# A change to a kernel

A Trainium2 kernel in raw Bass. Each change is traced through the code before it is run; then its result is given, and at the end why.

## The inputs

From the reference program:

~~~python
kernel_name = 'mk_rec_standalone_d1_rec_r8_2739f8'
_drawn_inputs = setup_inputs
def setup_inputs(seed: int=0):
    np.random.seed(seed)
    _w = jnp.asarray
    def _rec_inputs():
        import jax
        import jax.numpy as jnp
        _rk = jax.random.key(seed)
        r_diag_idx = jax.random.randint(jax.random.fold_in(_rk, 1), (2048, 32, 8), 0, 12500, jnp.int32)
        r_proc_idx = jax.random.randint(jax.random.fold_in(_rk, 2), (2048, 32, 8), 0, 12500, jnp.int32)
        return (r_diag_idx, r_proc_idx)
    r_diag_idx, r_proc_idx = _rec_inputs()
    def _L0_rec_setup():
        import jax, jax.numpy as jnp
        import numpy as np
        def _pool(embedding, idx):
            e = embedding[idx]
            return e.mean(axis=2).sum(axis=1)
        def _lstm(x, W_ih, W_hh, b_ih, b_hh):
            H = W_hh.shape[1]
            gx = x @ W_ih.T + (b_ih + b_hh)
            def step(carry, gx_t):
                h, c = carry
                gates = gx_t + h @ W_hh.T
                i, f, g, o = jnp.split(gates, 4)
                i, f, o = (jax.nn.sigmoid(i), jax.nn.sigmoid(f), jax.nn.sigmoid(o))
                g = jnp.tanh(g)
                c = f * c + i * g
                h = o * jnp.tanh(c)
                return ((h, c), h)
            h0 = jnp.zeros((H,), x.dtype)
            c0 = jnp.zeros((H,), x.dtype)
            _, hs = jax.lax.scan(step, (h0, c0), gx)
            return hs
        key = jax.random.key(seed)
        ks = jax.random.split(key, 12)
        T, A, B = (1024, 32, 8)
        V, D = (12500, 128)
        H1, H2, C = (512, 256, 100)
        s = 0.05
        return {'diag_idx': jax.random.randint(ks[0], (T, A, B), 0, V), 'proc_idx': jax.random.randint(ks[1], (T, A, B), 0, V), 'embedding': jax.random.normal(ks[2], (V, D), jnp.float32) * s, 'W_ih': jax.random.normal(ks[3], (4 * H1, 2 * D), jnp.float32) * s, 'W_hh': jax.random.normal(ks[4], (4 * H1, H1), jnp.float32) * s, 'b_ih': jax.random.normal(ks[5], (4 * H1,), jnp.float32) * s, 'b_hh': jax.random.normal(ks[6], (4 * H1,), jnp.float32) * s, 'W1': jax.random.normal(ks[7], (H2, H1), jnp.float32) * s, 'b1': jax.random.normal(ks[8], (H2,), jnp.float32) * s, 'W_out': jax.random.normal(ks[9], (C, H2), jnp.float32) * s, 'b_out': jax.random.normal(ks[10], (C,), jnp.float32) * s}
    _L0_rec_all = _L0_rec_setup()
    _L0_rec_in = {k: v for k, v in _L0_rec_all.items() if k in ('embedding', 'W_ih', 'W_hh', 'b_ih', 'b_hh', 'W1', 'b1', 'W_out', 'b_out')}
    del _L0_rec_all
    return {'r_diag_idx': r_diag_idx, 'r_proc_idx': r_proc_idx, 'L0_rec_embedding': _L0_rec_in['embedding'], 'L0_rec_W_ih': _L0_rec_in['W_ih'], 'L0_rec_W_hh': _L0_rec_in['W_hh'], 'L0_rec_b_ih': _L0_rec_in['b_ih'], 'L0_rec_b_hh': _L0_rec_in['b_hh'], 'L0_rec_W1': _L0_rec_in['W1'], 'L0_rec_b1': _L0_rec_in['b1'], 'L0_rec_W_out': _L0_rec_in['W_out'], 'L0_rec_b_out': _L0_rec_in['b_out']}
def setup_inputs(seed=0):
    import zlib
    import numpy as np
    out = dict(_drawn_inputs(seed))
    spreads = {}
    factors = {}
    for name, (base, spread) in spreads.items():
        noise = np.random.default_rng([zlib.crc32(name.encode()), seed]).standard_normal(out[name].shape)
        drawn = base * np.exp(spread * noise) if base else spread * noise
        out[name] = jnp.asarray(drawn.astype(out[name].dtype))
    for name, factor in factors.items():
        out[name] = (out[name] * factor).astype(out[name].dtype)
    return out
~~~

## The kernel

This version passes the check below. Parts that the changes do not touch are left out, as marked.

~~~python
from contextlib import ExitStack
import concourse.bass as bass
from concourse import mybir
ALU = mybir.AluOpType
ACT = mybir.ActivationFunctionType
AX = mybir.AxisListType
F32 = mybir.dt.float32
BF16 = mybir.dt.bfloat16
I32 = mybir.dt.int32
I16 = mybir.dt.int16
P = 128
T = 2048
V, D = 12500, 128
# ... lines 14 to 16 left out
ROWS = 2 * T
LO = 128
HI = -(-V // LO)
BLOCK = 128
BLOCKS = ROWS // BLOCK
UNIT = 8
UNITS = BLOCK // UNIT
CODE = LO + HI
# ... lines 25 to 30 stand in the diff
NJ = H // P
CH = 32
L = T // CH
WARM = 52
TOL = 2.0 ** -19
H2 = 256
C = 100
# ... lines 38 to 43 stand in the diff
    with ctx:
        def sb(name, shape, dt):
            return ctx.enter_context(nc.sbuf_tensor(name, shape, dt))
        def sem(name):
            return ctx.enter_context(nc.semaphore(name))
        tparts = sb("tparts", [P, 3 * HI * D], BF16)
        counts = sb("counts", [P, 2 * HI * BLOCK], BF16)
        codes = sb("codes", [P, 2 * UNIT * HALVES * CODE], BF16)
        whh = sb("whh", [P, KH * G4], F32)
        wih_sb = sb("wih", [P, 2 * G4], F32)
        bias3 = sb("bias3", [P, G4], BF16)
# ... lines 55 to 57 left out
        ramp = sb("ramp", [P, LO], I16)
        ramp32 = counts[:, 0:2 * LO].bitcast(I32)
        ident = sb("ident", [P, P], F32)
        shift = sb("shift", [P, P], F32)
        biassel = sb("biassel", [P, CH], BF16)
# ... lines 63 to 69 stand in the diff
        def tpart(n, k):
            return tparts_v[:, k * THI:(k + 1) * THI, n, :]
        def cnt(buf):
            return counts[:, buf * HI * BLOCK:(buf + 1) * HI * BLOCK].rearrange("p (h r) -> p h r", r=BLOCK)
        UC = UNIT * HALVES
        def lo_codes(buf):
            at = buf * UC * CODE
            return codes[:, at:at + UC * LO].rearrange("p (c v) -> p c v", v=LO)
        def hi_codes(buf):
# ... lines 79 to 89 stand in the diff
        wih = wih_sb[:, :].rearrange("p (k n) -> p k n", k=2)
        hs = counts[:, 0:2 * KH * T].bitcast(F32).rearrange("p (k c l) -> p k c l", k=KH, c=CH)
        hs_flat = counts[:, 0:2 * KH * T].bitcast(F32).rearrange("p (k t) -> p k t", k=KH)
        rest = tparts[:, :].bitcast(F32)
        taken = [0]
        def carve(n):
            taken[0] += n
            return rest[:, taken[0] - n:taken[0]]
        def tile(name, n):
            return sb(name, [P, n], F32)[:, :]
        gc = tile("gc", 2 * P)
# ... lines 101 to 109 stand in the diff
        agree_row = carve(1)
        redo = carve(1).bitcast(I32)
        w1_sb = carve(KH * H2).rearrange("p (k n) -> p k n", k=KH)
        wo_sb = carve(2 * C).rearrange("p (k n) -> p k n", k=2)
        b1_sb = carve(2)
# ... lines 115 to 117 left out
        whh_v = whh[:, :].rearrange("p (k n) -> p k n", k=KH)
        ps = ctx.enter_context(nc.psum_tensor("ps", [P, 8, 512], F32))
        X_BANK = 4
        T_BANK = 6
        S_BANK = 7
# ... lines 123 to 128 stand in the diff
            return lambda rows, s: ps[rows, 2 * par + s, 0:(3 * P if s == 0 else P)]
        EVERY = slice(0, P)
        raw_in = [sem(f"raw_in{i}") for i in range(2)]
# ... lines 132 to 135 left out
        x_full = sem("x_full")
        x_out = sem("x_out")
        x_half = sem("x_half")
# ... lines 139 to 145 stand in the diff
        rest1_done, rest2_done = sem("rest1_done"), sem("rest2_done")
        ones_set, ident_set, shift_set, biassel_set = (sem(x) for x in ("ones_set", "ident_set", "shift_set",
                                                                         "biassel_set"))
        ramp_ready = sem("ramp_ready")
        blank = sem("blank")
        whh_in, wih_in, bias_in, head_in = sem("whh_in"), sem("wih_in"), sem("bias_in"), sem("head_in")
        bias_zero = sem("bias_zero")
        biassel_zero = sem("biassel_zero")
        bias_split, bias_rest, bias3_zero = sem("bias_split"), sem("bias_rest"), sem("bias3_zero")
        warm_c_zero = sem("warm_c_zero")
        seam1 = sem("seam1")
        seam1_set = sem("seam1_set")
        seam2 = sem("seam2")
        compare = sem("compare")
        compare_step = sem("compare_step")
# ... lines 161 to 177 stand in the diff
                self.terms = sem(name + "_terms")
                self.c = sem(name + "_c")
                self.h = sem(name + "_h")
                self.turned = sem(name + "_turned")
                self.hT = sem(name + "_hT")
                self.kept = sem(name + "_kept")
        warm = Run("warm", False)
# ... lines 185 to 191 left out
        def _(sp):
# ... lines 193 to 196 left out
            full = table[0:(HI - 1) * LO, :].rearrange("(h l) d -> l h d", l=LO)
            for k in range(TCHUNKS):
                if k == 1:
                    sp.wait_ge(bias_zero, 1)
                    for q in range(3):
                        sp.dma_start(bias[32 * q:32 * q + 1, :], b_ih).then_inc(bias_in, 16)
                        sp.dma_start(bias[32 * q + 1:32 * q + 2, :], b_hh).then_inc(bias_in, 16)
                if k < TCHUNKS - 1:
                    sp.dma_start(stage(k).rearrange("p (h d) -> p h d", d=D),
                                 full[:, k * THI:(k + 1) * THI, :]).then_inc(table_in[k], 16)
                else:
                    sp.dma_start(stage(k)[:, 0:(THI - 1) * D].rearrange("p (h d) -> p h d", d=D),
                                 full[:, k * THI:HI - 1, :]).then_inc(table_in[k], 16)
# ... lines 210 to 246 stand in the diff
                with redo_needed(sp, 1):
                    with sp.Fori(1, CH - 1) as n:
                        sp.wait_ge(again.full[1], n * L)
                        run(again, n * L)
                sp.nop()
            sp.wait_ge(x_full, BLOCKS)
            sp.dma_start(w1_sb, w1.rearrange("p (k n) -> p k n", k=KH)).then_inc(head_in, 16)
# ... lines 254 to 262 left out
        def _(pe):
            def histogram(b, u, first_block=False):
# ... lines 265 to 268 left out
                for r in range(UNIT):
                    at = HI * (r % 4)
                    for half in range(HALVES):
                        col = r * HALVES + half
                        mm = nc.tensor.matmul(ps[:, 2 * (u % 2) + r // 4, at:at + HI], lo[:, col, :], hi[:, col, :],
                                              start=(half == 0), stop=(half == HALVES - 1))
                mm.then_inc(counts_full, 1)
            def pool_slice(b, par, u, of, table_waits=False):
                if u == 0:
                    pe.wait_ge(counts_out, b * UNITS + UNITS)
                c = cnt(par)
                for hi in range(HI * u // of, HI * (u + 1) // of):
                    if table_waits and (hi % THI == 0 or hi == HI * u // of):
                        pe.wait_ge(low_done, hi // THI + 1)
                    mm = nc.tensor.matmul(ps[:, X_BANK + par, 0:3 * D], c[:, hi, :], parts(hi),
# ... lines 284 to 293 stand in the diff
                s, c0, n = seg
                for j in range(NJ):
                    nc.tensor.matmul(place(quad(j), s), biassel[:, :],
                                     bias3[:, j * 512 + c0:j * 512 + c0 + n], start=True, stop=False)
            def x_part(place, seg, x, ks=(0, 1)):
# ... lines 299 to 313 stand in the diff
                pe.wait_ge(r.h, s + 1)
                nc.tensor.transpose(hT_ps, h_now, ident[:, :]).then_inc(r.turned, 1)
# ... lines 316 to 421 stand in the diff
            with redo_needed(pe, 0):
                pe.wait_ge(restarted, 1)
                run(again, 0, 0, lambda: None)
                vote(1)
                pe.wait_ge(again.kept, L + 2)
# ... lines 427 to 444 left out
            def head(n):
                pe.wait_ge(h1_ready, 2 * n + 2)
                for t in range(4):
# ... lines 448 to 452 left out
                    for m in range(2):
                        mm = nc.tensor.matmul(o, h1[n % 2][:, m, P * t:P * t + P], wo_sb[:, m, :],
                                              start=False, stop=(m == 1))
                    mm.then_inc(y_full, 1)
            hidden(0)
            for n in range(4):
                if n < 3:
                    hidden(n + 1)
# ... lines 461 to 476 stand in the diff
                nc.scalar.activation(cnt(par)[:, :, g * UNIT:(g + 1) * UNIT].rearrange("p h (b r) -> p h b r", b=2),
                                     at, ACT.Copy).then_inc(counts_out, 1)
            def x_rows_out(b, par):
                act.wait_ge(x_full, b + 1)
                nc.scalar.activation(xparts[:, par, :], ps[:, X_BANK + par, 0:3 * D], ACT.Copy,
                                     scale=1.0 / MEAN_OVER).then_inc(x_out, 1)
# ... lines 483 to 545 stand in the diff
                        s = base + 2 * i + par
                        act_gif(r, s, later(par))
                        act_o(r, s, later(par))
# ... lines 549 to 557 left out
            for n in range(4):
                if n >= 2:
                    act.wait_ge(y_full, 4 * (n - 1))
                for m in range(2):
                    q = 2 * n + m
                    act.wait_ge(h1_full, q + 1)
                    nc.scalar.activation(h1[n % 2][:, m, :], ps[:, q % 4, :], ACT.Relu,
                                         bias=b1_sb[:, m:m + 1]).then_inc(h1_ready, 1)
        @block.vector
        def _(dve):
            nc.vector.memset(biassel[:, :], 0.0).then_inc(biassel_zero, 1)
            dve.wait_ge(biassel_zero, 1)
            for q in range(3):
                last = nc.vector.memset(biassel[32 * q:32 * q + 2, :], 1.0)
# ... lines 572 to 575 left out
            def decode(b, buf):
                dve.wait_ge(raw_in[buf], 16 * b + 16)
                low16 = raw[:, buf, :].bitcast(I16).rearrange("p (c e) -> p c e", e=2)[:, :, 0:1]\
                    .to_broadcast([P, BLOCK * HALVES, 2])
                nc.vector.tensor_scalar(lo2[:, :, :], low16, LO - 1, None, ALU.bitwise_and).then_inc(decoded, 1)
                nc.vector.tensor_scalar(hi2[:, :, :], low16, 7, None, ALU.logical_shift_right).then_inc(decoded, 1)
            def one_hot(codes_v, n, pairs, u):
# ... lines 583 to 588 stand in the diff
                dve.wait_ge(r.terms, s + 1)
                nc.vector.tensor_tensor(c_now, products[:, 0:P], products[:, P:2 * P], ALU.add).then_inc(r.c, 1)
            def dve_h(r, s):
                dve.wait_ge(r.o, s + 1)
                dve.wait_ge(r.tc, s + 1)
                nc.vector.tensor_tensor(h_now, sig_o, tanh_c, ALU.mult).then_inc(r.h, 1)
# ... lines 595 to 599 left out
            def body(b, buf, turn, steps=True, first=False):
                if not first:
                    dve.wait_ge(codes_ready, b * UNITS)
                decode(turn, buf)
                dve.wait_ge(decoded, 2 * b + 2)
                for u in range(UNITS):
                    if not (first and u < 2):
                        dve.wait_ge(counts_full, b * UNITS + u - 1)
                    one_hot(lo_codes(u % 2), LO, lo2, u)
# ... lines 609 to 616 stand in the diff
            nc.vector.memset(bias3[96:128, :], 0.0).then_inc(bias3_zero, 1)
            body(0, 0, 0, steps=False, first=True)
            body(1, 1, 0, steps=False)
            body(2, 0, 1, steps=False)
            dve.wait_ge(warm_c_zero, 1)
# ... lines 622 to 627 stand in the diff
                with dve.Fori(0, L // 2) as i:
                    for par in range(2):
                        s = base + 2 * i + par
# ... lines 631 to 643 stand in the diff
                nc.vector.tensor_scalar(agree, sq, TOL * TOL, None, ALU.is_le).then_inc(compare_step, 1)
# ... lines 645 to 660 stand in the diff
                    with dve.Fori(1, CH - 1) as n:
                        dve.wait_ge(again.kept, n * L + 2)
                        dve.wait_ge(seam2, n + 2)
                        from_seam(restarted)
                        run(again, n * L)
                dve.nop()
            for y in range(T // P):
                dve.wait_ge(y_full, y + 1)
# ... lines 669 to 676 stand in the diff
            nc.gpsimd.memset(ones[:, :], 1.0).then_inc(ones_set, 1)
            pool.wait_ge(blank, 2)
            nc.gpsimd.affine_select(out=ident[:, :], in_=ident[:, :], compare_op=ALU.not_equal, fill=1.0,
                                    base=0, pattern=[[-1, P]], channel_multiplier=1).then_inc(ident_set, 1)
            nc.gpsimd.affine_select(out=shift[:, :], in_=shift[:, :], compare_op=ALU.not_equal, fill=1.0,
                                    base=1, pattern=[[-1, P]], channel_multiplier=1).then_inc(blank, 1)
            pool.wait_ge(blank, 3)
            nc.gpsimd.memset(shift[:, :].rearrange("p (j c) -> p j c", c=CH)[:, :, 0:1], 0.0).then_inc(shift_set, 1)
# ... lines 685 to 698 stand in the diff
                nc.gpsimd.tensor_tensor(mid, mid, low, ALU.add).then_inc(x_half, 1)
                pool.wait_ge(x_half, b + 1)
                nc.gpsimd.tensor_tensor(top, top, mid, ALU.add).then_inc(x_summed, 1)
            with pool.Fori(0, BLOCKS // 2) as i:
                for par in range(2):
                    sum_parts(2 * i + par, par)
            def keep(r, l, par):
# ... lines 706 to 766 left out
~~~

## The check

Each version is built for the chip and then run in the instruction-level simulator with its race detector on. The run must end, and the outputs must be finite and agree with the reference within bounds. A version can fail by a data race, a semaphore race, a deadlock, NaN or inf, wrong values, a read of memory that it has not written, or a refusal by the build. The simulator fills memory that was never written with NaN and refuses most reads of bytes that still belong to an earlier tile.

## Change 1, to the kernel above

~~~diff
--- before.py
+++ after.py
@@ -25,6 +25,7 @@
 TCHUNKS = 7
 THI = HI // TCHUNKS
 STAGED = 4
+GXBUFS = 4
 H = 512
 G4 = 4 * H
 KH = H // P
@@ -38,6 +39,9 @@
 FIRST = L - WARM
 WARM_BLOCKS = WARM // 2
 HALF = UNITS // 2
+FIRST_STEPS = 3
+WARM_END = FIRST_STEPS + WARM_BLOCKS
+SPLIT_AT = [[7 * (k // 2) + at[k % 2] for k in range(TCHUNKS)] for at in ((-2, 0), (1, 4), (6, 9))]
 GIF, OUTG = (0, 0, 384), (1, 384, 128)
 def lstm_kernel(nc, raw_idx, table, w_ih, w_hh, b_ih, b_hh, w1, b1, w_out, b_out, out):
     ctx = ExitStack()
@@ -63,7 +67,7 @@
         ones = sb("ones", [P, P], F32)
         xparts = sb("xparts", [P, 2, 3 * D], F32)
         xT_new = sb("xT_new", [P, 2, BLOCK], F32)
-        xT_old = sb("xT_old", [P, 2, BLOCK], F32)
+        gx_new = sb("gx_new", [P, 2, 4 * P], F32)
         tparts_v = tparts[:, :].rearrange("p (h n d) -> p h n d", n=3, d=D)
         def parts(hi):
             return tparts[:, hi * 3 * D:(hi + 1) * 3 * D]
@@ -79,11 +83,12 @@
             at = buf * UC * CODE + UC * LO
             return codes[:, at:at + UC * HI].rearrange("p (c v) -> p c v", v=HI)
         SW = THI * D
-        late_stage = counts[:, HI * BLOCK:HI * BLOCK + 2 * (TCHUNKS - STAGED) * SW].bitcast(F32)
+        first_stage = counts[:, HI * BLOCK:HI * BLOCK + 2 * (TCHUNKS - STAGED) * SW].bitcast(F32)
         def stage(k):
-            if k < STAGED:
-                return whh[:, k * SW:(k + 1) * SW]
-            return late_stage[:, (k - STAGED) * SW:(k - STAGED + 1) * SW]
+            if k < TCHUNKS - STAGED:
+                return first_stage[:, k * SW:(k + 1) * SW]
+            k -= TCHUNKS - STAGED
+            return whh[:, k * SW:(k + 1) * SW]
         def stage_v(k):
             return stage(k).rearrange("p (h d) -> p h d", d=D)
         bias = wih_sb[:, 0:G4]
@@ -101,9 +106,11 @@
         sig_if = tile("sig_if", 2 * P)
         products = tile("products", 2 * P)
         tanh_g, c_now = gc[:, 0:P], gc[:, P:2 * P]
-        sig_o, tanh_c, h_now = (tile(name, P) for name in ("sig_o", "tanh_c", "h_now"))
+        tanh_c = products[:, 0:P]
+        sig_o, h_now = (tile(name, P) for name in ("sig_o", "h_now"))
         hT = [tile(f"hT{i}", P) for i in range(2)]
-        start = tile("start", 2 * P)
+        start = carve(2 * P)
+        gx_old = carve(GXBUFS * 4 * P).rearrange("p (m n) -> p m n", m=GXBUFS)
         diff = carve(2 * P)
         sq = carve(2 * P)
         agree = carve(2 * P)
@@ -123,6 +130,8 @@
         def xT_ps(par):
             return ps[:, T_BANK, par * BLOCK:(par + 1) * BLOCK]
         hT_ps = ps[:, T_BANK, 2 * P:3 * P]
+        seam_ps = ps[:, T_BANK, 2 * P:4 * P]
+        votes_ps = ps[0:1, S_BANK, 0:1]
         def early(par):
             return lambda rows, s: ps[rows, S_BANK, 0:3 * P] if s == 0 else ps[rows, X_BANK + par, 3 * P:4 * P]
         def later(par):
@@ -139,7 +148,9 @@
         x_summed = sem("x_summed")
         xT_full = sem("xT_full")
         xT_out = sem("xT_out")
-        xT_kept = [sem(f"xT_kept{i}") for i in range(2)]
+        gx_full = sem("gx_full")
+        gx_out = sem("gx_out")
+        gx_kept = [sem(f"gx_kept{i}") for i in range(2)]
         table_in = [sem(f"table_in{k}") for k in range(TCHUNKS)]
         tail_zero = sem("tail_zero")
         top_done, mid_done, low_done = sem("top_done"), sem("mid_done"), sem("low_done")
@@ -161,17 +172,19 @@
         agree_sum = sem("agree_sum")
         redo_set = sem("redo_set")
         restarted = sem("restarted")
+        start_kept = sem("start_kept")
         h1_full = sem("h1_full")
         h1_ready = sem("h1_ready")
         y_full = sem("y_full")
         y_out = sem("y_out")
         stored = sem("stored")
-        x_dram = nc.dram_tensor("x_dram", (BLOCKS, P, BLOCK), F32, kind="Internal").ap()
+        gx_dram = nc.dram_tensor("gx_dram", (L, P, 4 * P), F32, kind="Internal").ap()
         class Run:
             def __init__(self, name, keep):
                 self.keep = keep
-                self.x_in = [sem(f"{name}_x_in{i}") for i in range(2)]
+                self.x_in = [sem(f"{name}_x_in{i}") for i in range(GXBUFS)]
                 self.full = [sem(f"{name}_full{s}") for s in range(2)]
+                self.gates = self.full if keep else [sem(f"{name}_gates{s}") for s in range(2)]
                 self.gif = sem(name + "_gif")
                 self.tc = sem(name + "_tc")
                 self.o = sem(name + "_o")
@@ -210,37 +223,42 @@
                     sp.wait_ge(tail_zero, 1)
                     sp.dma_start(stage(k)[0:V - (HI - 1) * LO, (THI - 1) * D:THI * D],
                                  table[(HI - 1) * LO:V, :]).then_inc(table_in[k], 16)
-            sp.wait_ge(bias_split, 3)
-            sp.dma_start(wih_sb[:, :], w_ih).then_inc(wih_in, 16)
-            sp.wait_ge(low_done, STAGED)
-            sp.dma_start(whh[:, :], w_hh).then_inc(whh_in, 16)
             def next_raw(b, buf):
                 sp.wait_ge(decoded, 2 * b + 2)
                 load_raw(b + 2, buf)
-            def keep_x(b, par, slot):
-                sp.wait_ge(xT_out, b + 1)
-                sp.dma_start(x_dram[slot], xT_new[:, par, :]).then_inc(xT_kept[par], 16)
+            def keep_gx(s, buf, step):
+                sp.wait_ge(gx_out, 2 * s + 2)
+                sp.dma_start(gx_dram[step], gx_new[:, buf, :]).then_inc(gx_kept[buf], 16)
             for b in range(3):
                 next_raw(b, b % 2)
-                if b == 2:
-                    keep_x(0, 0, FIRST // 2)
-            with sp.Fori(0, WARM_BLOCKS // 2 - 1) as i:
+                if b == 1:
+                    sp.wait_ge(low_done, TCHUNKS)
+                    sp.dma_start(whh[:, :], w_hh).then_inc(whh_in, 16)
+                    sp.wait_ge(bias_split, 3)
+                    sp.dma_start(wih_sb[:, :], w_ih).then_inc(wih_in, 16)
+            with sp.Fori(0, WARM_BLOCKS // 2) as i:
                 for e in range(2):
                     next_raw(2 * i + e + 3, 1 - e)
-                    keep_x(2 * i + e + 1, 1 - e, 2 * i + e + 1 + FIRST // 2)
-            for b in range(WARM_BLOCKS + 1, BLOCKS + 2):
-                if b + 2 < BLOCKS:
-                    next_raw(b, b % 2)
-                keep_x(b - 2, b % 2, (b - 2 + FIRST // 2) % (BLOCKS))
+                    for half in range(2):
+                        s = 2 * (2 * i + e) + half
+                        keep_gx(s, half, s + FIRST)
+            for b in range(WARM_BLOCKS, BLOCKS):
+                if b + 5 < BLOCKS:
+                    next_raw(b + 3, (b + 3) % 2)
+                for half in range(2):
+                    keep_gx(2 * b + half, half, 2 * (b - WARM_BLOCKS) + half)
+            def load_gx(r, step, m):
+                sp.dma_start(gx_old[:, m, :], gx_dram[step]).then_inc(r.x_in[m], 16)
             def run(r, base):
-                for m in range(2):
-                    sp.dma_start(xT_old[:, m, :], x_dram[m]).then_inc(r.x_in[m], 16)
-                with sp.Fori(1, L // 4) as i:
-                    for m in range(2):
-                        sp.wait_ge(r.full[1], base + 4 * i + 2 * m - 2)
-                        sp.dma_start(xT_old[:, m, :], x_dram[2 * i + m]).then_inc(r.x_in[m], 16)
-            for par in range(2):
-                sp.wait_ge(xT_kept[par], 16 * (BLOCKS // 2))
+                for m in range(GXBUFS):
+                    load_gx(r, m, m)
+                with sp.Fori(1, L // GXBUFS) as i:
+                    for m in range(GXBUFS):
+                        sp.wait_ge(r.full[1], base + GXBUFS * i + m - (GXBUFS - 1))
+                        load_gx(r, GXBUFS * i + m, m)
+            sp.wait_ge(x_full, BLOCKS)
+            for buf in range(2):
+                sp.wait_ge(gx_kept[buf], 16 * BLOCKS)
             run(main, 0)
             with redo_needed(sp, 0):
                 run(again, 0)
@@ -284,10 +302,6 @@
                                           start=(hi == 0), stop=(hi == HI - 1))
                 if u == of - 1:
                     mm.then_inc(x_full, 1)
-            def turn(b, par):
-                pe.wait_ge(x_summed, b + 1)
-                nc.tensor.transpose(ps[:, XT_BANK, par * BLOCK:(par + 1) * BLOCK], xparts[:, par, 0:D],
-                                    ident[:, :]).then_inc(xT_full, 1)
             def quad(j):
                 return slice(CH * j, CH * j + CH)
             def bias_part(place, seg):
@@ -299,15 +313,17 @@
                 s, c0, n = seg
                 for k in ks:
                     for j in range(NJ):
-                        nc.tensor.matmul(place(quad(j), s), x[:, CH * k:CH * k + CH],
-                                         wih[:, k, j * 512 + c0:j * 512 + c0 + n], start=False, stop=False)
+                        mm = nc.tensor.matmul(place(quad(j), s), x[:, CH * k:CH * k + CH],
+                                              wih[:, k, j * 512 + c0:j * 512 + c0 + n],
+                                              start=False, stop=(k == 1))
+                return mm
             def h_part(r, place, seg, par, ks=range(KH)):
                 s, c0, n = seg
                 for k in ks:
                     for j in range(NJ):
                         mm = nc.tensor.matmul(place(quad(j), s), hT[par][:, CH * k:CH * k + CH],
                                               whh_v[:, k, j * 512 + c0:j * 512 + c0 + n],
-                                              start=False, stop=(k == KH - 1))
+                                              start=(k == 0 and not r.keep), stop=(k == KH - 1))
                 if KH - 1 in ks:
                     mm.then_inc(r.full[s], 1)
             def turn_h(r, s):
@@ -316,106 +332,131 @@
             def turn_x(b, par):
                 pe.wait_ge(x_summed, b + 1)
                 nc.tensor.transpose(xT_ps(par), xparts[:, par, 0:D], ident[:, :]).then_inc(xT_full, 1)
-            def beside(u, b, par, last):
+            def gx_gif(par, x, ks):
+                if 0 in ks:
+                    bias_part(early(par), GIF)
+                mm = x_part(early(par), GIF, x, ks)
+                if 1 in ks:
+                    mm.then_inc(gx_full, 1)
+            def gx_o(par, x):
+                bias_part(early(par), OUTG)
+                x_part(early(par), OUTG, x).then_inc(gx_full, 1)
+            def x_of(par, half):
+                return xT_new[:, par, half * 2 * CH:(half + 1) * 2 * CH]
+            def beside(u, b, par, steps):
                 v, half = u % HALF, u // HALF
                 s, place = 2 * b + half, early(1 - par)
-                x = xT_new[:, par, half * 2 * CH:(half + 1) * 2 * CH]
-                x_next = xT_new[:, half ^ par, (1 - half) * 2 * CH:(2 - half) * 2 * CH]
-                if v == 0:
-                    pe.wait_ge(warm.hT, s + 1)
-                if v < KH:
-                    h_part(warm, place, GIF, half, (v,))
-                if v == 4:
+                if steps:
+                    if v == 0:
+                        pe.wait_ge(gx_out, 2 * s + 1)
+                        pe.wait_ge(warm.hT, s + 1)
+                        h_part(warm, place, GIF, half, (0, 1))
+                    if v in (1, 2):
+                        h_part(warm, place, GIF, half, (v + 1,))
+                if v == 3:
                     if half == 0:
                         pe.wait_ge(x_out, b + 2)
+                    elif not steps:
+                        pe.wait_ge(gx_out, 2 * s)
+                    gx_o(1 - par, x_of(par, half))
+                if v == 4 and steps:
+                    pe.wait_ge(gx_out, 2 * s + 2)
+                    h_part(warm, place, OUTG, half)
+                if v == 5:
+                    if steps:
+                        pe.wait_ge(warm.gif, s + 1)
                     else:
-                        pe.wait_ge(warm.o, s)
-                    bias_part(place, OUTG)
-                    x_part(place, OUTG, x)
-                if v == 5:
-                    h_part(warm, place, OUTG, half)
-                if v == 6 and not last:
-                    pe.wait_ge(warm.gif, s + 1)
-                    bias_part(place, GIF)
+                        pe.wait_ge(gx_out, 2 * s + 1)
                     if half == 1:
                         pe.wait_ge(xT_out, b + 2)
-                    x_part(place, GIF, x_next, (0,))
-                if v == 7 and not last:
-                    x_part(place, GIF, x_next, (1,))
-            def body(b, par, table_waits=False, pool=True, turn=True, steps=True, last=False):
+                    gx_gif(1 - par, x_of(half ^ par, 1 - half), (0,))
+                if v == 6:
+                    gx_gif(1 - par, x_of(half ^ par, 1 - half), (1,))
+            def body(b, par, table_waits=False, pool=True, turn=True, x=True, steps=True):
                 for u in range(UNITS):
                     histogram(b, u, first_block=not pool)
-                    if steps and u % HALF == HALF - 1:
+                    if x and steps and u % HALF == HALF - 1:
                         turn_h(warm, 2 * (b - 3) + u // HALF)
                     if pool:
                         pool_slice(b - 1, 1 - par, u, UNITS, table_waits)
-                    if steps:
-                        beside(u, b - 3, 1 - par, last and u // HALF == 1)
+                    if x:
+                        beside(u, b - 3, 1 - par, steps)
                     if turn and u == 2:
+                        if not steps and b == WARM_END:
+                            pe.wait_ge(seam1_set, 1)
                         turn_x(b - 2, par)
-            body(0, 0, pool=False, turn=False, steps=False)
-            pe.wait_ge(ident_set, 1)
-            body(1, 1, table_waits=True, turn=False, steps=False)
-            body(2, 0, steps=False)
+            body(0, 0, pool=False, turn=False, x=False)
+            body(1, 1, table_waits=True, turn=False, x=False)
+            body(2, 0, x=False)
             pe.wait_ge(bias_split, 3)
             pe.wait_ge(bias3_zero, 1)
             pe.wait_ge(biassel_set, 1)
-            bias_part(early(0), GIF)
             pe.wait_ge(wih_in, 16)
             pe.wait_ge(xT_out, 1)
-            x_part(early(0), GIF, xT_new[:, 0, 0:2 * CH])
+            gx_gif(1, x_of(0, 0), (0, 1))
             pe.wait_ge(whh_in, 16)
-            with pe.Fori(0, WARM_BLOCKS // 2 - 1) as i:
+            with pe.Fori(0, WARM_BLOCKS // 2) as i:
                 for e in range(2):
                     body(2 * i + e + 3, 1 - e)
-            for b in range(WARM_BLOCKS + 1, WARM_BLOCKS + 3):
-                body(b, b % 2, last=(b == WARM_BLOCKS + 2))
+            def seam(done):
+                nc.tensor.matmul(seam_ps[:, 0:P], shift[:, :], c_now, start=True, stop=True)
+                nc.tensor.matmul(seam_ps[:, P:2 * P], h_now, shift[:, :], start=True, stop=True).then_inc(done, 1)
+            pe.wait_ge(warm.hT, WARM + 1)
+            pe.wait_ge(shift_set, 1)
+            seam(seam1)
             for b in range(WARM_BLOCKS + 3, BLOCKS):
                 body(b, b % 2, steps=False)
+            def gx(s, seg):
+                par = s // 2 % 2
+                pe.wait_ge(gx_out, 2 * s - 1 if seg is GIF else 2 * s)
+                if seg is GIF:
+                    gx_gif(par, x_of(par, s % 2), (0, 1))
+                else:
+                    gx_o(1 - par, x_of(par, s % 2))
+            s = 2 * (BLOCKS - 3)
             pool_slice(BLOCKS - 1, 1, 0, 2)
             turn_x(BLOCKS - 2, 0)
+            pe.wait_ge(x_out, BLOCKS - 1)
+            gx(s, OUTG)
+            gx(s + 1, GIF)
+            gx(s + 1, OUTG)
             pool_slice(BLOCKS - 1, 1, 1, 2)
+            pe.wait_ge(xT_out, BLOCKS - 1)
+            gx(s + 2, GIF)
+            pe.wait_ge(x_out, BLOCKS)
+            gx(s + 2, OUTG)
+            gx(s + 3, GIF)
             turn_x(BLOCKS - 1, 1)
-            def step(r, s, q, more):
+            gx(s + 3, OUTG)
+            pe.wait_ge(xT_out, BLOCKS)
+            for t in (s + 4, s + 5):
+                gx(t, GIF)
+                gx(t, OUTG)
+            def gx_part(r, place, m, loads):
+                pe.wait_ge(r.x_in[m], loads)
+                for g, c0, n in (GIF, OUTG):
+                    nc.tensor.matmul(place(EVERY, g), ident[:, :], gx_old[:, m, c0:c0 + n], start=True, stop=False)
+            def step(r, s, q, loads):
                 par = q % 2
                 h_part(r, later(par), GIF, par)
                 h_part(r, later(par), OUTG, par)
-                if more is not None:
-                    place = later(1 - par)
-                    n = (q + 1) % 4
-                    x = xT_old[:, n // 2, n % 2 * 2 * CH:(n % 2 + 1) * 2 * CH]
-                    bias_part(place, OUTG)
-                    bias_part(place, GIF)
-                    if n % 2 == 0:
-                        pe.wait_ge(r.x_in[n // 2], more)
-                    x_part(place, OUTG, x)
-                    x_part(place, GIF, x, (0,))
+                if loads is not None:
+                    gx_part(r, later(1 - par), (q + 1) % GXBUFS, loads)
                 turn_h(r, s)
-                if more is not None:
-                    x_part(place, GIF, x, (1,))
-                    pe.wait_ge(r.hT, s + 1)
+                pe.wait_ge(r.hT, s + 1)
             def run(r, base, turns, begin):
-                bias_part(later(0), OUTG)
-                bias_part(later(0), GIF)
-                pe.wait_ge(r.x_in[0], turns + 16)
-                x_part(later(0), OUTG, xT_old[:, 0, 0:2 * CH])
-                x_part(later(0), GIF, xT_old[:, 0, 0:2 * CH])
+                gx_part(r, later(0), 0, turns + 16)
                 begin()
                 with pe.Fori(0, L // 4 - 1) as i:
                     for q in range(4):
                         step(r, base + 4 * i + q, q, turns + 16 * i + (32 if q == 3 else 16))
                 for q in range(4):
                     step(r, base + L - 4 + q, q, turns + 4 * L if q < 3 else None)
-            def seam(done):
-                nc.tensor.matmul(ps[:, S_BANK, 0:P], shift[:, :], c_now, start=True, stop=True)
-                nc.tensor.matmul(ps[:, S_BANK, P:2 * P], h_now, shift[:, :], start=True, stop=True).then_inc(done, 1)
-            pe.wait_ge(shift_set, 1)
-            seam(seam1)
             run(main, 0, 0, lambda: pe.wait_ge(seam1_set, 1))
             def vote(n):
                 seam(seam2)
                 pe.wait_ge(compare, n + 1)
-                nc.tensor.matmul(ps[0:1, S_BANK, 2 * P:2 * P + 1], agree_row, ones[:, 0:1], start=True, stop=True)\
+                nc.tensor.matmul(votes_ps, agree_row, ones[:, 0:1], start=True, stop=True)\
                     .then_inc(agree_sum, 1)
             vote(0)
             pe.wait_ge(main.kept, L + 2)
@@ -461,16 +502,13 @@
                 head(n)
         @block.scalar
         def _(act):
-            def split(step):
-                if step < TCHUNKS:
-                    act.wait_ge(table_in[step], 32 if step == TCHUNKS - 1 else 16)
-                    nc.scalar.activation(tpart(0, step), stage_v(step), ACT.Copy).then_inc(top_done, 1)
-                if 0 <= step - 1 < TCHUNKS:
-                    act.wait_ge(rest1_done, step)
-                    nc.scalar.activation(tpart(1, step - 1), stage_v(step - 1), ACT.Copy).then_inc(mid_done, 1)
-                if 0 <= step - 2 < TCHUNKS:
-                    act.wait_ge(rest2_done, step - 1)
-                    nc.scalar.activation(tpart(2, step - 2), stage_v(step - 2), ACT.Copy).then_inc(low_done, 1)
+            def split(part_n, k):
+                if part_n == 0:
+                    act.wait_ge(table_in[k], 32 if k == TCHUNKS - 1 else 16)
+                else:
+                    act.wait_ge((rest1_done, rest2_done)[part_n - 1], k + 1)
+                nc.scalar.activation(tpart(part_n, k), stage_v(k), ACT.Copy)\
+                    .then_inc((top_done, mid_done, low_done)[part_n], 1)
             def take_counts(b, par, g):
                 act.wait_ge(counts_full, b * UNITS + g + 1)
                 at = ps[:, 2 * (g % 2):2 * (g % 2) + 2, 0:4 * HI].rearrange("p b (r h) -> p h b r", h=HI)
@@ -483,63 +521,97 @@
             def x_turned_out(b, par):
                 act.wait_ge(xT_full, b + 1)
                 nc.scalar.activation(xT_new[:, par, :], xT_ps(par), ACT.Copy).then_inc(xT_out, 1)
+            def gx_gif_out(s, buf, par, kept):
+                if kept is not None:
+                    act.wait_ge(gx_kept[buf], kept)
+                act.wait_ge(gx_full, 2 * s + 1)
+                nc.scalar.activation(gx_new[:, buf, 0:3 * P], early(par)(EVERY, 0), ACT.Copy).then_inc(gx_out, 1)
+            def gx_o_out(s, buf, par):
+                act.wait_ge(gx_full, 2 * s + 2)
+                nc.scalar.activation(gx_new[:, buf, 3 * P:4 * P], early(par)(EVERY, 1), ACT.Copy).then_inc(gx_out, 1)
             def act_gif(r, s, place):
-                act.wait_ge(r.full[0], s + 1)
+                act.wait_ge(r.gates[0], s + 1)
                 nc.scalar.activation(sig_if, place(EVERY, 0)[:, P:3 * P], ACT.Sigmoid)
                 nc.scalar.activation(tanh_g, place(EVERY, 0)[:, 0:P], ACT.Tanh).then_inc(r.gif, 1)
             def act_o(r, s, place):
-                act.wait_ge(r.full[1], s + 1)
+                act.wait_ge(r.gates[1], s + 1)
                 nc.scalar.activation(sig_o, place(EVERY, 1), ACT.Sigmoid).then_inc(r.o, 1)
             def act_c(r, s):
                 act.wait_ge(r.c, s + 1)
                 nc.scalar.activation(tanh_c, c_now, ACT.Tanh).then_inc(r.tc, 1)
-            def body(b, par, turn=True, steps=True, stored=None, parts=False):
+            def body(b, par, turn=True, x=True, steps=True, splits=None):
                 if turn:
                     x_rows_out(b - 2, par)
                 for u in range(UNITS):
-                    if parts and u % 2 == 0:
-                        split(u // 2)
                     take_counts(b, par, u)
+                    if splits is not None:
+                        splits(b * UNITS + u)
                     if turn and u == 3:
-                        if stored is not None:
-                            act.wait_ge(xT_kept[par], stored)
                         x_turned_out(b - 2, par)
-                    if steps:
-                        s = 2 * (b - 3) + u // HALF
-                        if u % HALF == 3:
-                            act_gif(warm, s, early(par))
-                        if u % HALF == 5:
+                    if x:
+                        v, half = u % HALF, u // HALF
+                        s = 2 * (b - 3) + half
+                        if v == 3:
+                            if steps:
+                                act_gif(warm, s, early(par))
+                            gx_o_out(s, half, par)
+                        if steps and v == 4:
                             act_c(warm, s)
+                        if steps and v == 5:
                             act_o(warm, s, early(par))
-                        if u % HALF == 7:
-                            act.wait_ge(warm.turned, s + 1)
-                            nc.scalar.activation(hT[1 - u // HALF], hT_ps, ACT.Copy).then_inc(warm.hT, 1)
+                        if v == 6:
+                            first = half == 0 and b is FIRST_STEPS
+                            gx_gif_out(s + 1, 1 - half, par, None if first else 16 * (b - 3 + half))
+                        if v == 7:
+                            if steps:
+                                act.wait_ge(warm.turned, s + 1)
+                                nc.scalar.activation(hT[1 - half], hT_ps, ACT.Copy).then_inc(warm.hT, 1)
             act.wait_ge(ones_set, 1)
             nc.scalar.activation(xparts[:, 0, 0:1], ones[:, 0:1], ACT.Sigmoid)
             nc.scalar.activation(hT[0], ones[:, :], ACT.Copy, scale=0.0).then_inc(warm.hT, 1)
-            act.wait_ge(bias_in, 16 * 6)
-            nc.scalar.activation(bias3[0:96, :], bias[0:96, :], ACT.Copy).then_inc(bias_split, 1)
-            act.wait_ge(bias_rest, 1)
-            nc.scalar.activation(bias3[32:64, :], bias[32:64, :], ACT.Copy)
-            nc.scalar.activation(bias3[64:96, :], bias[64:96, :], ACT.Copy).then_inc(bias_split, 1)
-            act.wait_ge(bias_rest, 2)
-            nc.scalar.activation(bias3[64:96, :], bias[64:96, :], ACT.Copy).then_inc(bias_split, 1)
-            body(0, 0, turn=False, steps=False, parts=True)
-            split(UNITS // 2)
-            act.wait_ge(low_done, TCHUNKS)
-            body(1, 1, turn=False, steps=False)
-            body(2, 0, steps=False)
-            body(3, 1)
+            def split_biases():
+                act.wait_ge(bias_in, 16 * 6)
+                nc.scalar.activation(bias3[0:96, :], bias[0:96, :], ACT.Copy).then_inc(bias_split, 1)
+                act.wait_ge(bias_rest, 1)
+                nc.scalar.activation(bias3[32:64, :], bias[32:64, :], ACT.Copy)
+                nc.scalar.activation(bias3[64:96, :], bias[64:96, :], ACT.Copy).then_inc(bias_split, 1)
+                act.wait_ge(bias_rest, 2)
+                nc.scalar.activation(bias3[64:96, :], bias[64:96, :], ACT.Copy).then_inc(bias_split, 1)
+            def splits(unit):
+                for k in range(TCHUNKS):
+                    for part_n in range(3):
+                        if unit == SPLIT_AT[part_n][k]:
+                            split(part_n, k)
+            split(0, 0)
+            body(0, 0, turn=False, x=False, splits=splits)
+            act.wait_ge(low_done, TCHUNKS - STAGED)
+            body(1, 1, turn=False, x=False, splits=splits)
+            split_biases()
+            body(2, 0, x=False)
+            gx_gif_out(0, 0, 1, None)
+            body(FIRST_STEPS, 1)
             with act.Fori(0, WARM_BLOCKS // 2 - 1) as i:
                 for e in range(2):
-                    body(2 * i + e + 4, e, stored=16 * i + 16)
-            body(WARM_BLOCKS + 2, 0, stored=8 * WARM_BLOCKS)
+                    body(2 * i + e + 4, e)
+            body(WARM_BLOCKS + 2, 0)
             for b in range(WARM_BLOCKS + 3, BLOCKS):
-                body(b, b % 2, steps=False, stored=16 * ((b - 2) // 2))
-            for par in range(2):
-                x_rows_out(BLOCKS - 2 + par, par)
-                act.wait_ge(xT_kept[par], 16 * (BLOCKS // 2 - 1))
-                x_turned_out(BLOCKS - 2 + par, par)
+                body(b, b % 2, steps=False)
+            def gx_out_of(s, seg):
+                if seg is GIF:
+                    gx_gif_out(s, s % 2, 0, 16 * (s // 2))
+                else:
+                    gx_o_out(s, s % 2, 1 - s // 2 % 2)
+            s = 2 * (BLOCKS - 3)
+            x_rows_out(BLOCKS - 2, 0)
+            x_turned_out(BLOCKS - 2, 0)
+            for t, seg in ((s, OUTG), (s + 1, GIF), (s + 1, OUTG)):
+                gx_out_of(t, seg)
+            x_rows_out(BLOCKS - 1, 1)
+            for t, seg in ((s + 2, GIF), (s + 2, OUTG), (s + 3, GIF)):
+                gx_out_of(t, seg)
+            x_turned_out(BLOCKS - 1, 1)
+            for t, seg in ((s + 3, OUTG), (s + 4, GIF), (s + 4, OUTG), (s + 5, GIF), (s + 5, OUTG)):
+                gx_out_of(t, seg)
             def run(r, base):
                 with act.Fori(0, L // 2) as i:
                     for par in range(2):
@@ -583,6 +655,11 @@
                 c = pairs[:, UC * u:UC * u + UC, :].unsqueeze(2).to_broadcast([P, UC, n // 2, 2])
                 r = ramp[:, 0:n].rearrange("p (v e) -> p v e", e=2).unsqueeze(1).to_broadcast([P, UC, n // 2, 2])
                 return nc.vector.tensor_tensor(codes_v.rearrange("p c (v e) -> p c v e", e=2), c, r, ALU.is_equal)
+            def add_gx(r, s, par, buf, seg):
+                g, c0, n = seg
+                dve.wait_ge(r.full[g], s + 1)
+                at = early(par)(EVERY, g)
+                nc.vector.tensor_tensor(at, at, gx_new[:, buf, c0:c0 + n], ALU.add).then_inc(r.gates[g], 1)
             def dve_c(r, s):
                 dve.wait_ge(r.gif, s + 1)
                 nc.vector.tensor_tensor(products, sig_if, gc, ALU.mult).then_inc(r.terms, 1)
@@ -609,8 +686,12 @@
                     one_hot(hi_codes(u % 2), HI, hi2, u).then_inc(codes_ready, 1)
                     if steps:
                         s = 2 * (b - 3) + u // HALF
+                        if u % HALF == 4:
+                            add_gx(warm, s, buf, u // HALF, GIF)
+                        if u % HALF == 5:
+                            dve_c(warm, s)
                         if u % HALF == 6:
-                            dve_c(warm, s)
+                            add_gx(warm, s, buf, u // HALF, OUTG)
                         if u % HALF == 7:
                             dve_h(warm, s)
             nc.vector.memset(c_now, 0.0).then_inc(warm_c_zero, 1)
@@ -622,6 +703,11 @@
             with dve.Fori(0, WARM_BLOCKS // 2) as i:
                 for e in range(2):
                     body(2 * i + e + 3, 1 - e, i + 1 + e)
+            def from_seam(done):
+                nc.vector.tensor_copy(c_now, seam_ps[:, 0:P])
+                nc.vector.tensor_copy(hT[0], seam_ps[:, P:2 * P]).then_inc(done, 1)
+            dve.wait_ge(seam1, 1)
+            from_seam(seam1_set)
             for b in range(WARM_BLOCKS + 3, BLOCKS):
                 body(b, b % 2, b // 2, steps=False)
             def run(r, base):
@@ -631,13 +717,14 @@
                         dve_c(r, s)
                         dve_h(r, s)
                         dve_hT(r, s, par)
-            def from_seam(done):
-                nc.vector.tensor_copy(c_now, ps[:, S_BANK, 0:P])
-                nc.vector.tensor_copy(hT[0], ps[:, S_BANK, P:2 * P])
-                nc.vector.tensor_copy(start, ps[:, S_BANK, 0:2 * P]).then_inc(done, 1)
+            def keep_start(done, n):
+                dve.wait_ge(done, n)
+                nc.vector.tensor_copy(start[:, 0:P], c_now)
+                nc.vector.tensor_copy(start[:, P:2 * P], hT[0]).then_inc(start_kept, 1)
+                dve.wait_ge(start_kept, n)
             def vote(n):
                 dve.wait_ge(seam2, n + 1)
-                nc.vector.tensor_tensor(diff, ps[:, S_BANK, 0:2 * P], start, ALU.subtract).then_inc(compare_step, 1)
+                nc.vector.tensor_tensor(diff, seam_ps, start, ALU.subtract).then_inc(compare_step, 1)
                 dve.wait_ge(compare_step, 3 * n + 1)
                 nc.vector.tensor_tensor(sq, diff, diff, ALU.mult).then_inc(compare_step, 1)
                 dve.wait_ge(compare_step, 3 * n + 2)
@@ -645,16 +732,16 @@
                 dve.wait_ge(compare_step, 3 * n + 3)
                 nc.vector.tensor_reduce(agree_row, agree, AX.X, ALU.add).then_inc(compare, 1)
                 dve.wait_ge(agree_sum, n + 1)
-                nc.vector.tensor_scalar(redo[0:1, :], ps[0:1, S_BANK, 2 * P:2 * P + 1], float(2 * P * P), None, ALU.is_lt)\
+                nc.vector.tensor_scalar(redo[0:1, :], votes_ps, float(2 * P * P), None, ALU.is_lt)\
                     .then_inc(redo_set, 1)
-            dve.wait_ge(seam1, 1)
-            dve.wait_ge(warm.hT, WARM + 1)
-            from_seam(seam1_set)
+            dve.wait_ge(x_full, BLOCKS)
+            keep_start(seam1_set, 1)
             run(main, 0)
             vote(0)
             with redo_needed(dve, 0):
                 dve.wait_ge(main.kept, L + 2)
                 from_seam(restarted)
+                keep_start(restarted, 1)
                 run(again, 0)
                 vote(1)
                 with redo_needed(dve, 1):
@@ -669,8 +756,8 @@
                 nc.vector.tensor_copy(out_sb[:, y, :], ps[:, 4 + y % 2, 0:C]).then_inc(y_out, 1)
         @block.gpsimd
         def _(pool):
+            nc.gpsimd.iota(ramp32, pattern=[[1, LO]], base=0, channel_multiplier=0).then_inc(ramp_ready, 1)
             nc.gpsimd.memset(bias, 0.0).then_inc(bias_zero, 1)
-            nc.gpsimd.iota(ramp32, pattern=[[1, LO]], base=0, channel_multiplier=0).then_inc(ramp_ready, 1)
             nc.gpsimd.memset(stage(TCHUNKS - 1)[:, (THI - 1) * D:THI * D], 0.0).then_inc(tail_zero, 1)
             nc.gpsimd.memset(ident[:, :], 0.0).then_inc(blank, 1)
             nc.gpsimd.memset(shift[:, :], 0.0).then_inc(blank, 1)
@@ -685,14 +772,14 @@
             def rest(n, k, wait, done):
                 pool.wait_ge(wait, k + 1)
                 nc.gpsimd.tensor_tensor(stage_v(k), stage_v(k), tpart(n, k), ALU.subtract).then_inc(done, 1)
-            for part_n, rows in enumerate((slice(0, 96), slice(64, 96))):
-                pool.wait_ge(bias_split, part_n + 1)
-                nc.gpsimd.tensor_tensor(bias[rows, :], bias[rows, :], bias3[rows, :], ALU.subtract).then_inc(bias_rest, 1)
             for step in range(TCHUNKS + 1):
                 if step < TCHUNKS:
                     rest(0, step, top_done, rest1_done)
                 if step >= 1:
                     rest(1, step - 1, mid_done, rest2_done)
+            for part_n, rows in enumerate((slice(0, 96), slice(64, 96))):
+                pool.wait_ge(bias_split, part_n + 1)
+                nc.gpsimd.tensor_tensor(bias[rows, :], bias[rows, :], bias3[rows, :], ALU.subtract).then_inc(bias_rest, 1)
             def sum_parts(b, par):
                 pool.wait_ge(x_out, b + 1)
                 top, mid, low = (xparts[:, par, n * D:(n + 1) * D] for n in range(3))
~~~

### Trace

1. Hunks in order.
 - Constants: `GXBUFS`, `FIRST_STEPS`, `WARM_END`, `SPLIT_AT`.
 - SBUF: `xT_old` becomes `gx_new`. Stage chunks 0-2 move to `counts` buffer 1 and 3-6 to `whh`. `tanh_c` aliases `products`. `start` and `gx_old` are carved from `tparts`.
 - PSUM: `seam_ps` (T_BANK, 2P:4P) and `votes_ps` (S_BANK).
 - Semaphores: `gx_full`, `gx_out`, `gx_kept`, `start_kept`, four `x_in`, `gates`. DRAM: `gx_dram`.
 - SP: weight loads move; `keep_gx` and `load_gx` are new.
 - PE: the input product is computed once per step, evacuated, and reloaded through `ident`. The seam moves after block 28.
 - ACT: splits are spread over units; `gx_gif_out` and `gx_o_out` are new.
 - DVE: `add_gx`, `keep_start`, an earlier `from_seam`. Pool: reordered.

2. Space. T=2048 gives L=64, FIRST=12, WARM_BLOCKS=26, BLOCKS=32; HI=98, SW=1792. Large tiles in bytes per partition: 75264 + 50176 + codes 14464 (HALVES 2, from 256 indices per row) + 32768 + 16384 + 4096 = 193152. Small tiles: ramp 256, ident, shift and ones 1536, biassel 64, xparts 3072, xT_new 1024, gx_new 4096, giving 203200. Gate tiles are 5120, giving 208320. Three hidden declarations remain. If they are raw, lo2 and hi2, about 4096, the sum is near 212416 against about 212,800. The net growth is 1536 bytes. It appears to fit narrowly, with the hidden sizes unconfirmed. Carves use about 8 K of 18816 words.

3. Stages. `first_stage` spans 6×1792=10752 of buffer 1's 12544 elements; `whh` holds 7168 of 8192. ACT executes `act.wait_ge(low_done, TCHUNKS - STAGED)` before body 1 writes `cnt(1)`. `SPLIT_AT` gives top -2,0,5,7,12,14,19, mid 1,4,8,11,15,18,22 and low 6,9,13,16,20,23,27, so lows 0-2 fall inside body 0.
 Could Pool's order block ACT? `rest(1,k)` follows `rest(0,k+1)`. Low 4 at unit 20 needs top 5 at 14; low 5 at 23 needs top 6 at 19. Both precede.
 Could PE block ACT? `pool_slice` first needs chunk 6 at u=13 of body 1. ACT issues low 6 after `take_counts(11)`, so no cycle arises.

4. SP. At b=1 it waits `low_done` 7, then `bias_split` 3. By then raw blocks 0-3 are requested, so bodies 1 and 2 finish without it. `split_biases` runs after body 1, while Pool's bias subtraction comes after all table rests. `whh` and `wih_sb` are overwritten only after their last stage readers. Raw block 31 is loaded by `next_raw(29)` at b=26.

5. `ident_set` lost its printed PE wait. The first PE use is `turn_x(0)`, behind `x_summed`, a completion of a later Pool instruction. Each Q7 core takes instructions in order, and an instruction completes after all eight cores, so the earlier `ident` write has landed.

6. Warm step. Take body 3, s=0. PE at v=0 waits `gx_out` 1, then `h_part` starts in S_BANK with `start=(k==0 and not r.keep)`. `full[0]` rises at v=2. DVE adds at u=4 and raises `gates[0]`, and ACT's `act_gif` at v=3 waits for it. DVE u=4 needs only histograms 0-2, so ACT at unit 3 blocks nobody it needs.
 `act_o` at v=5 waits for DVE's add at u=6, which needs histograms 0-4; those need no later ACT work. `act_c` at v=4 needs DVE u=5, likewise reachable. At u=7 PE's `turn_h` needs `dve_h`, then ACT copies `hT`. The half closes.

7. S_BANK reuse: `gx_gif` for s+1 at v=5 waits `warm.gif` s+1, so DVE and ACT have finished. The OUTG region at half 0 waits `x_out` b+2. At half 1 with steps, `warm.hT` s+1 at v=0 follows the previous `act_o`. `h_part`'s start clears has_written bits over a whole bank and quadrant, as the Trainium skill's PSUM page says. Pooling is then in the other X bank, so no open group is lost. The next block's pooling in this bank waits for `counts_out` of unit 15, after `act_o` at unit 13.

8. `gx_new`. In body b the s+1 write uses buffer 1-half and waits `16 * (b - 3 + half)`. At b=3, half 0 has no earlier store; half 1 waits 16 for step 0. A middle trip at b=10, half 0 waits 112, seven stores of steps 1..13. DVE's reads precede `gates`, which ACT consumed in `act_o` before v=6. `add_gx` has one PSUM input and one SBUF input and writes fp32, which is legal.
 The DMA waits `gx_out` 2s+2, matching ACT's sequence gif(s), o(s). Each buffer ends at 16×32=512, equal to `16 * BLOCKS`.

9. `tanh_c` over `products`: ACT writes after `r.c`, after DVE read both halves. DVE rewrites them only after its own `dve_h`. Closed by `dve.wait_ge(r.tc, s + 1)` for ACT's write, and for DVE's own read by the next `dve_c`'s wait on `r.gif`, which follows `r.h` through PE.

10. Early seam. PE waits `warm.hT` 53 (52 steps plus the initial one), then writes `seam_ps`. DVE copies into `c_now` and `hT[0]`. PE's next T_BANK write, `turn_x` in body 29, waits `seam1_set`, as `WARM_END` is 29. The remaining bodies touch neither target.
 Does `start` overwrite live table parts? `dve.wait_ge(x_full, BLOCKS)` precedes `keep_start`, and SP waits likewise before filling `gx_old`.

11. Tail. Body 31 ends with gif(58). PE then does the first pool half and block 30's transpose; o(58), gif(59), o(59); the second pool half; gif(60), o(60), gif(61); block 31's transpose; and the rest. ACT mirrors it: `x_rows_out(31)` precedes gif(60), `x_turned_out(31)` follows gif(61). Waits read 2s-1 and 2s, each satisfied by the prior evacuation. o(60) in X bank 1 waits `x_out` 32. There is no cycle and no live bank.
 DRAM slots: s 0..51 go to 12..63, and blocks 26..31 to 0..11. All 64 are filled.

12. Main run. Load i of buffer m waits `full[1]` ≥ 4i+m-3, the step that last used it. PE awaits 16 for steps 1-3, 32 for step 4, and finally 256, sixteen loads. `gx_part` starts whole banks and `h_part` continues with start False provided `again` and `main` keep; their constructions are in left-out lines. Bank reuse is guarded by `pe.wait_ge(r.hT, s + 1)`.

13. Votes. `hT_ps` overlaps `seam_ps`, but the final `hT` wait precedes `seam(seam2)`. In the redo path, `keep_start(restarted, 1)` waits `start_kept` 1, already met. The reader is `vote(1)`, long after the run's cross-engine waits, and later `c_now` writes follow `dve_c`'s wait on `r.terms`, which a DVE instruction behind these copies raises. This closes.

14. Weighing. No certain fault was found. The riskiest new access is DVE's in-place add in S_BANK between PE and ACT, closed by `full`, `gates` and `warm.gif`. Residual doubt lies in the space margin and the dropped `ident_set` wait. The forecast is a pass.

Verdict before the run: it passes the check (chance of passing: 80 in 100).

### Result

The version passed the check.

## Why change 1 passed

A near version failed with a data race:

~~~text
PsumBankConflict: PSUM bank conflict (core 0): DVE READ(ps) and the earlier PE WRITE(ps) both use PSUM bank 6, partitions 0-31, and nothing orders them: the earlier instruction is PE instruction #16856 and engine DVE is only synchronized with PE instructions through #16854.
Prior Instruction I-4577 :  PE Matmult out=[dt.float32@ps_set+3456:[[4096, 128], [1, 128]]] in=[dt.float32@shift_set:[[128, 128], [1, 128]], dt.float32@h_now_set:[[128, 128], [1, 128]]] start_tensor_calc=True stop_tensor_calc=True tile_size=(128, 128) tile_position=(0, 0)  update:S[seam2]++1
[cut]
~~~

From that version to this one:

~~~diff
--- before.py
+++ after.py
@@ -444,6 +444,5 @@
                     gx_part(r, later(1 - par), (q + 1) % GXBUFS, loads)
                 turn_h(r, s)
-                if loads is not None:
-                    pe.wait_ge(r.hT, s + 1)
+                pe.wait_ge(r.hT, s + 1)
             def run(r, base, turns, begin):
                 gx_part(r, later(0), 0, turns + 16)
~~~

The easiest place to break is the hand-over from a run's last step to `vote`. The change puts `seam_ps` in T_BANK at columns `2 * P:4 * P`, over `hT_ps` at `2 * P:3 * P`. `turn_h` transposes into `hT_ps`, DVE then copies it (the body of `dve_hT` is not printed), and PE goes on to `seam(seam2)`. The last step has `loads` None, so a wait tied to loads would be skipped exactly there. The unconditional `pe.wait_ge(r.hT, s + 1)` makes PE wait for that copy.

The near version had the wait under `if loads is not None:`. Its message names a PE matmul at offset 3456, which is 6×512 + 256 + 128, so the second half of `seam_ps`; it updates `seam2`. DVE was synchronized only through PE #16854, likely the transpose, while the matmul is #16856. The unordered DVE read is likely the `hT_ps` copy, since `vote` reads only after `seam2`. The message does not name the run.

In the kernel before, `seam` wrote S_BANK, so its conditional wait sufficed. The rule comes from the message and the Trainium skill's PSUM page: two engines must not touch one bank and quadrant unordered, whatever the columns. On a chip the near version risks a collision; not run.

The trace in hindsight. The forecast was right. Step 13 decided it: "the final `hT` wait precedes `seam(seam2)`" is the very order that the near version lacked. Step 14 ranked the in-place add in S_BANK as the riskiest access and did not return to this hand-over, where the near version broke. Step 2 rested on three hidden declarations, step 12 on the hidden construction of `main` and `again`, and step 13 on the unprinted `dve_hT`. The pass settles that the kernel fits, and that the checker accepts the dropped `ident_set` wait of step 5; it settles nothing about the chip for that wait.

To carry over. When a PSUM result moves into a bank that another engine reads, find the last read of that bank before the new write and check that its wait also runs in the loop's final, peeled trip.
